# A change to a kernel

A Trainium2 kernel in raw Bass. Each change is traced through the code before it is run; then its result is given, and at the end why.

## The inputs

The reference program's inputs, by name, type and shape:

~~~text
x: float32 [32, 64, 256]
ctx_512: float32 [32, 1601, 64]
L0_xattn_Wq: float32 [256, 256]
L0_xattn_Wkv_expand: float32 [512, 64]
L0_xattn_Wout: float32 [256, 256]
L0_attn_Wq: float32 [256, 2048]
L0_attn_Wk: float32 [256, 512]
L0_attn_Wv: float32 [256, 512]
L0_attn_Wo: float32 [2048, 256]
L0_ffn_norm_w: float32 [256]
L0_ffn_w_gv: float32 [2048, 256]
L0_ffn_w_out: float32 [256, 1024]
~~~

## The kernel

This version passes the check below. Parts that the changes do not touch are left out, as marked.

~~~python
from contextlib import ExitStack
import numpy as np
import concourse.bass as bass
from concourse import mybir
F32 = mybir.dt.float32
F32R = mybir.dt.float32r
BF16 = mybir.dt.bfloat16
F16 = mybir.dt.float16
ALU = mybir.AluOpType
ACT = mybir.ActivationFunctionType
AX = mybir.AxisListType
ADD_ALL = bass.bass_isa.ReduceOp.add
P = 128
BATCH, SQ, D = 32, 64, 256
L = 64
ROWS = BATCH * SQ
TILES = ROWS // P
CT = 4
CHUNKS = TILES // CT
CR = CT * P
CB = CR // SQ
KD = D // P
XH, XD = 16, 16
OCT = 8
HQ = 4
XV = XD + 1
AH, AG, AD = 16, 4, 128
PAIRS = AH // 2
GH = AH // AG
FH = 4 * D
FK = FH // P
HALF = FH // 2
EPS = 1e-5
QB = 127.0
STEP, INV, WORTH = 0, 1, 2
BASE = 1536
ROUND = 1.5 * 2.0 ** 23 + 0x6600
PIECE = 512
U = 4
UNITS = TILES // 2
LATE = 3 * CT // 2 - 2
LAST = TILES - 1
SLOTS = 3 * CT
def build(nc, x, ctxT, x_wqT, x_wkT, x_wvT, x_woutT, a_wq, a_wk, a_wv, a_wo, f_norm, f_wgvT, f_woutT,
          c_ident, c_causal, c_cosq, c_cosk, out):
    es = ExitStack()
    with es:
        def sb(name, shape, dt=F32):
            return es.enter_context(nc.sbuf_tensor(name, shape, dt))
        def sem(name):
            return es.enter_context(nc.semaphore(name))
        xres = sb("xres", [P, TILES, D])
        ident = sb("ident", [P, P])
        ident_bf = sb("ident_bf", [P, P], BF16)
        ident_h = sb("ident_h", [P, P], F16)
        causal = sb("causal", [P, SQ])
        causal_bf = sb("causal_bf", [P, OCT * SQ], BF16)
# ... lines 58 to 88 left out
        with ExitStack() as p1:
            def sb1(name, shape, dt=F32):
                return p1.enter_context(nc.sbuf_tensor(name, shape, dt))
# ... lines 92 to 104 left out
        with ExitStack() as p2:
            def sb2(name, shape, dt=F32):
                return p2.enter_context(nc.sbuf_tensor(name, shape, dt))
# ... lines 108 to 119 left out
        with ExitStack() as p3:
            def sb3(name, shape, dt=F32):
                return p3.enter_context(nc.sbuf_tensor(name, shape, dt))
# ... lines 123 to 126 left out
        psum = es.enter_context(nc.psum_tensor("psum", [P, 8, 512], F32))
# ... lines 128 to 146 left out
        s_vone = sem("block_diagonal_v_steps")
        s_set_dve = sem("vector_set_up")
        s_psplit = sem("pool_split_steps")
# ... lines 150 to 164 left out
        p1_hn = sem("p1_rows_normalised")
# ... lines 166 to 175 left out
        p1_ke = sem("p1_k_in_sbuf")
        p1_ve = sem("p1_v_in_sbuf")
        p1_s = sem("p1_scores_ready")
        p1_mx = sem("p1_max_ready")
        p1_sh = sem("p1_scores_shifted")
# ... lines 181 to 244 left out
        def bank(i, n=1):
            return psum[:, i:i + n, :].rearrange("p b n -> p (b n)")
        def f32(ap):
            return ap.bitcast(F32)
        w_slices = [wgv[:, 0, :].bitcast(F32)[:, 0:2 * PIECE],
                    wdown[:, :, :].rearrange("p k n -> p (k n)").bitcast(F32)[:, 0:PIECE]]
        x_d = x.rearrange("(t p) c -> p t c", p=P)
        out_d = out.rearrange("(t p) c -> p t c", p=P)
        def has(c, o):
            return not isinstance(c, int) or 0 <= c * CT + o < TILES
        def attended(c, i, first):
            if i < 2:
                return [] if first else [(c - 1, AG - 1, i % 2)]
            return [(c, i // 2 - 1, i % 2)]
        def o_rows(t, s, e):
            return t[:, s, :, :].rearrange("p h (t e q) -> p e t h q", t=2, e=2)[:, e, :, :, :]
        def projected(c, i, first):
            if i < 3:
                return None if first else (c - 1, AG - 2 + (i + 1) // 2, (i + 1) % 2)
            return c, (i - 3) // 2, (i - 3) % 2
        def centred_at(d):
            return 3 * (d - LATE) - 2
        def rounded_at(d):
            return 3 * (d - LATE)
        def turned_at(d):
            return max(2, 3 * (d - LATE) + 1)
        def out_bank(t):
            return psum[:, 6 if t % 2 and t > turned_at(UNITS - 1) else 7, 0:D]
        def unit_banks(d):
            return 2 if d < LATE else 6
        def k_on_p(w):
            return w.rearrange("(k p) n -> p k n", p=P)
# ... lines 277 to 279 left out
        def cols(dram, sbuf_list, k, n0):
            return dram[:, k, n0:n0 + PIECE], [t[:, k, n0:n0 + PIECE] for t in sbuf_list]
# ... lines 282 to 284 left out
        N_Q_K_V = len(att_pieces)
# ... lines 286 to 291 left out
        N_ATT, N_MLP = len(att_pieces), len(mlp_pieces)
        CHUNK_PIECES = N_ATT // CHUNKS
        def low_bits(ap):
            return ap.bitcast(F16).rearrange("p (n two) -> p n two", two=2)[:, :, 0]
        def turn_rounded(dst, src):
            return nc.tensor.matmul(dst, low_bits(src), ident_h[:, :], start=True, stop=True)
        def transpose(dst, src, idn):
            return nc.tensor.matmul(dst, src, idn, start=True, stop=True, is_transpose=True)
        block = es.enter_context(nc.Block())
        @block.sync
        def _(sp):
            def load_x(c):
                sp.dma_start(xres[:, c * CT:(c + 1) * CT, :],
                             x_d[:, c * CT:(c + 1) * CT, :]).then_inc(s_x[c], 16)
            def load_piece(i):
                if i >= 2:
                    sp.wait_ge(s_pieceused, i - 1)
                dst, src = stage[:, i % 2, :], (att_pieces + mlp_pieces)[i][0]
                if len(src.shape) == 3:
                    dst = dst.rearrange("p (k n) -> p k n", k=src.shape[1])
                sp.dma_start(dst, src).then_inc(s_piece[i % 2], 16)
            def load_ctx(c):
                if c >= 2:
                    sp.wait_ge(p1_v, c - 1)
                for r in range(2):
                    sp.dma_start(ctx_c[r * L:(r + 1) * L, c % 2, :], ctxT[:, c * CR:(c + 1) * CR]).then_inc(s_ctx[c % 2], 16)
            def spread_k(c):
                sp.wait_ge(p1_ke, c + 1)
                if c == 1:
                    sp.wait_ge(s_kzero, 1)
                for half in range(2):
                    bs = slice(half * CB // 2, (half + 1) * CB // 2)
                    for h in range(OCT):
                        rows = slice(h * XD, (h + 1) * XD)
                        sp.dma_start(kbd[rows, c % 2, bs, :, h % HQ, :], kraw[rows, bs, :, :]).then_inc(p1_kbd[half], 16)
            def load_slices(c):
                if c >= 1:
                    sp.wait_ge(s_abs, c * 2)
                for w, flat in zip(w_slices, (gv_flat, fo_flat)):
                    n = w.shape[1]
                    sp.dma_start(w, flat[:, c * n:(c + 1) * n]).then_inc(s_fpiece, 16)
# ... lines 333 to 372 left out
        def _(pool):
            nc.gpsimd.memset(on_sb[:, 0, :], 0.0).then_inc(s_spare, 1)
            nc.gpsimd.memset(kbd[:, 1, :, :, :, :], 0.0).then_inc(s_kzero, 1)
            pool.wait_ge(s_power, 1)
            def inv_root(use, c, ready, n_uses=1):
                pool.wait_ge(s_mv, ready)
                sl = slice(c * CT, (c + 1) * CT)
                nc.gpsimd.tensor_tensor(rstd[:, use:use + n_uses, sl], veps[:, use:use + n_uses, sl],
                                        power[:, 0:n_uses * CT].rearrange("p (u t) -> p u t", u=n_uses),
                                        ALU.pow).then_inc(s_rstd, 1)
            def split(i):
                hi, lo = att_pieces[i][1]
                pool.wait_ge(s_piece[i % 2], 16 * (i // 2 + 1))
                nc.gpsimd.tensor_scalar(hi, stage[:, i % 2, :], 1.0, 0.0, ALU.mult, ALU.add).then_inc(s_psplit, 1)
                pool.wait_ge(s_psplit, i + 1)
                nc.gpsimd.tensor_tensor(lo, stage[:, i % 2, :], f32(hi), ALU.subtract).then_inc(s_pieceused, 1)
            for half, (ready, done) in enumerate(((s_mv0, s_rstd0), (s_mv, s_rstd))):
                pool.wait_ge(ready, 1)
                two = slice(2 * half, 2 * half + 2)
                nc.gpsimd.tensor_tensor(rstd[:, 0, two], veps[:, 0, two], power[:, 0:2], ALU.pow).then_inc(done, 1)
            for c in range(CHUNKS):
                for i in range(CHUNK_PIECES):
                    if i == 1 and c + 1 == CHUNKS:
                        pool.wait_ge(p2_hn, CT)
                    split(c * CHUNK_PIECES + i)
                    if i == (1 if c == 0 else 0) and c + 1 < CHUNKS:
                        inv_root(0, c + 1, max(2 * c, 1) + 1)
                        pool.wait_ge(p1_hn, (c + 2) * CT)
                    if i == 3 and c == 1:
                        inv_root(1, 0, 4)
            pool.wait_ge(p1_s, TILES)
            pool.wait_ge(s_abs, 2 * CHUNKS)
            nc.gpsimd.partition_all_reduce(wtot[:, :, :].rearrange("p w c -> p (w c)"),
                                           wabs[:, :, :].rearrange("p w c -> p (w c)"),
                                           P, ADD_ALL).then_inc(s_tot, 1)
            inv_root(1, 1, 6)
            pool.wait_ge(s_scale, 1)
            for i, (src, (dst,), which) in enumerate(mlp_pieces):
                n, b = N_ATT + i, (N_ATT + i) % 2
                if i == 6 or i == 8:
                    inv_root(1, i // 2 - 1, i // 2 + 4)
                pool.wait_ge(s_piece[b], 16 * (n // 2 + 1))
                st = stage[:, b, :]
                nc.gpsimd.tensor_scalar(st, st, winv[:, which:which + 1], 1.0,
                                        ALU.mult, ALU.min).then_inc(s_pq, 1)
                pool.wait_ge(s_pq, 2 * i + 1)
                nc.gpsimd.tensor_scalar(st, st, -1.0, ROUND, ALU.max, ALU.add).then_inc(s_pq, 1)
                pool.wait_ge(s_pq, 2 * i + 2)
                nc.gpsimd.tensor_scalar(dst, st, -ROUND, None, ALU.add).then_inc(s_pieceused, 1)
            pool.wait_ge(s_norm, 16)
            def round_half(t, h):
                pool.wait_ge(p3_f, 3 * t + 2)
                if t >= 2:
                    pool.wait_ge(p3_hT, t - 1)
                hs = slice(h * HALF, (h + 1) * HALF)
                nc.gpsimd.tensor_scalar(hidr[:, t % 2, hs], hid[:, t % 2, hs],
                                        rowf[:, t % U, INV:INV + 1], ROUND, ALU.mult, ALU.add).then_inc(p3_t3, 1)
            def add_rows(t):
                pool.wait_ge(p3_r, 2 * t + 2)
                pool.wait_ge(p3_ys, t + 1)
                nc.gpsimd.tensor_tensor(xres[:, t, :], xres[:, t, :], ys[:, t % 2, :], ALU.add).then_inc(p3_y, 1)
            def weigh_rows(t):
                pool.wait_ge(p3_n, t + 1)
                nc.gpsimd.tensor_tensor(u_sb[:, t % 2, :], u_sb[:, t % 2, :], norm_w[:, :],
                                        ALU.mult).then_inc(p3_u, 1)
            def normalise_residual(t):
                nc.gpsimd.tensor_scalar(ln_sb[:, t % 2, :], xres[:, t, :], mv[:, t, 0:1], rstd[:, 2, t:t + 1],
                                        ALU.subtract, ALU.mult).then_inc(p3_r, 1)
            def add_residual(t):
                pool.wait_ge(p3_r, 2 * t + 1)
                nc.gpsimd.tensor_tensor(xres[:, t, :], xres[:, t, :], ln_sb[:, t % 2, :],
                                        ALU.add).then_inc(p3_r, 1)
# ... lines 445 to 472 left out
        def _(act):
# ... lines 474 to 478 left out
            nc.scalar.preload_act_table(ACT.Exp)
            def k_heads(c, banks, bs, heads):
                for h in heads:
                    last = nc.scalar.activation(
                        kbd[:, c % 2, bs, :, h, :].rearrange("p b m k -> p m b k"),
                        bank(banks, 2).rearrange("p (m b k) -> p m b k", m=KD, b=CB)[:, :, bs, :],
                        ACT.Identity, scale=own[:, h:h + 1])
                return last
            def k_front(c):
                act.wait_ge(p1_k, c + 1)
                if c >= 2:
                    for half in range(2):
                        act.wait_ge(p1_kbd[half], (c - 1) * OCT * 16)
                nc.scalar.copy(kraw[:, :, :, :].rearrange("p b m k -> p m b k"),
                               bank(2, 2).rearrange("p (m b k) -> p m b k", m=KD, b=CB)).then_inc(p1_ke, 1)
            def v_front(c, banks=2):
                act.wait_ge(p1_v, c + 1)
                if has(c, -1):
                    act.wait_ge(p1_o, c * CT)
                else:
                    act.wait_ge(s_vone, 2)
                for e in range(2):
                    rows = slice(e * SQ, (e + 1) * SQ)
                    last = nc.scalar.copy(
                        vbd[rows, :, :, e, 0:XD],
                        psum[rows, banks:banks + 2, :].rearrange("p c (b g v) -> p (c b) g v", b=CB // 2, g=OCT))
                last.then_inc(p1_ve, 1)
            def h_front(c):
                act.wait_ge(p1_hT, c + 1)
                nc.scalar.copy(hT_hi[:, :, :], bank(2, 2)).then_inc(p1_hi, 1)
            def h_front_2(c, banks=0):
                act.wait_ge(p2_hT, c + 1)
                nc.scalar.copy(hT_hi[:, :, :], bank(banks, 2)).then_inc(p2_hi, 1)
            def q_front(c):
                act.wait_ge(p1_q, c + 1)
                nc.scalar.mul(qT_sb[:, :], bank(2, 2), XD ** -0.5).then_inc(p1_qe, 1)
            def evacuate_probs(c, o):
                act.wait_ge(p1_pT, c * CT + o + 1)
                nc.scalar.copy(pT_sb[:, o % 2, :], bank(4, 2)).then_inc(p1_pe, 1)
            def evacuate_oT(c, o):
                act.wait_ge(p1_oT, c * CT + o + 1)
                nc.scalar.copy(xoT[:, :, :], psum[:, 7, D:2 * D]).then_inc(p1_oe, 1)
            def phase_1(c, more):
                for j in range(CT):
                    if has(c, j - 1):
                        evacuate_probs(c, j - 1)
                    if has(c, j - 2):
                        evacuate_oT(c, j - 2)
                    if j == 2 and more:
                        h_front(c + 1)
                    if j == 1 and not more:
                        h_front_2(0, banks=2)
                    act.wait_ge(p1_sh, c * CT + j + 1)
                    nc.scalar.activation(sc_sb[:, j % 2, :], sc_sb[:, j % 2, :],
                                         ACT.Exp).then_inc(p1_p, 1)
                    if j == 1 and more:
                        k_front(c + 1)
                    if j == 3 and more:
                        q_front(c + 1)
                    if j == 0 and has(c, -1):
                        v_front(c)
            def first_h(half, turned, done):
                rows = slice(half * 2 * P, (half + 1) * 2 * P)
                act.wait_ge(turned, 1)
                nc.scalar.copy(hT_hi[:, :, rows], bank(2 + half).rearrange("p (k r) -> p k r", k=KD)).then_inc(done, 1)
            def first_q(half, projected, done):
                rows = slice(half * 2 * P, (half + 1) * 2 * P)
                act.wait_ge(projected, 1)
                nc.scalar.mul(qT1[:, :, rows], bank(6 + half).rearrange("p (m r) -> p m r", m=KD),
                              XD ** -0.5).then_inc(done, 1)
            act.wait_ge(s_wq, 16)
            nc.scalar.copy(xwq_hi[:, :, :], xwq_raw).then_inc(s_wqhi, 1)
# ... lines 551 to 554 left out
            first_h(0, p1_hT0, p1_hi0)
            first_h(1, p1_hT, p1_hi)
            k_heads(0, 4, early, (2, 3)).then_inc(p1_ke0, 1)
            first_q(0, p1_q0, p1_qe0)
            first_q(1, p1_q, p1_qe)
            k_heads(0, 4, late, range(HQ)).then_inc(p1_ke, 1)
            v_front(0, banks=2)
            phase_1(0, True)
            for it in range(1, CHUNKS - 1):
                phase_1(it, True)
            phase_1(CHUNKS - 1, False)
            evacuate_probs(CHUNKS - 1, CT - 1)
            evacuate_oT(CHUNKS - 1, CT - 2)
            evacuate_oT(CHUNKS - 1, CT - 1)
            def v_front(c, j):
                act.wait_ge(p2_v, c * CT + j + 1)
                nc.scalar.copy(v_hi[:, j, :], bank(j % 2)).then_inc(p2_vh, 1)
            def evacuate_o(c, g, s, e):
                act.wait_ge(p2_o, (c * AG + g) * 2 + s + 1)
                nc.scalar.copy(o_rows(oT_hi, s, e),
                               bank(4 + e).rearrange("p (t h q) -> p t h q", t=2, h=GH)).then_inc(p2_oh, 1)
            def sum_slices(c):
                act.wait_ge(s_fpiece, c * 32 + 32)
                for i, w in enumerate(w_slices):
                    nc.scalar.activation(w, w, ACT.Abs, accum_out=wabs[:, i, c:c + 1]).then_inc(s_abs, 1)
# ... lines 580 to 589 left out
            def evacuate_unit(d):
                act.wait_ge(p3_qT, d + 1)
                t = 2 * d % SLOTS
                if 2 * d >= SLOTS:
                    act.wait_ge(p3_gv, 2 * (t + 2))
                nc.scalar.activation(uT_sb[:, t:t + 2, :], bank(unit_banks(d)), ACT.Identity,
                                     bias=unround_bias[:, 0:1]).then_inc(p3_qe, 1)
            def gate(t, h):
                act.wait_ge(p3_gv, 2 * t + h + 1)
                if t >= 1:
                    act.wait_ge(p3_h, 2 * t + h - 1)
                nc.scalar.activation(silu[:, h, :], bank(2 * h), ACT.Silu,
                                     scale=rowx[:, WORTH, t:t + 1]).then_inc(p3_sg, 1)
            def round_hidden():
                t = LAST
                act.wait_ge(p3_f, 3 * t + 2)
                act.wait_ge(p3_hT, t - 1)
                nc.scalar.activation(hidr[:, t % 2, 0:HALF], hid[:, t % 2, 0:HALF], ACT.Identity,
                                     bias=round_bias[:, 0:1],
                                     scale=rowf[:, t % U, INV:INV + 1]).then_inc(p3_t2, 1)
# ... lines 610 to 619 left out
            def scale_output(t):
                act.wait_ge(p3_o, t + 1)
                act.wait_ge(p3_f, 3 * t + 3)
                if t >= 2:
                    act.wait_ge(p3_y, t - 1)
                nc.scalar.activation(ys[:, t % 2, :], out_bank(t), ACT.Copy,
                                     scale=rowf[:, t % U, WORTH:WORTH + 1]).then_inc(p3_ys, 1)
# ... lines 627 to 685 left out
        def _(dve):
# ... lines 687 to 689 left out
            def chunk_stats(use, first, n):
                tile_stats(first)
                joined_stats(use, first, n)
            def tile_stats(first):
                for j in range(CT):
                    nc.vector.bn_stats(bn[:, j, :], xres[:, first + j, :]).then_inc(s_stat, 1)
            def joined_stats(use, first, n):
                dve.wait_ge(s_stat, n * 2 * CT + CT)
                nc.vector.memset(carrier[:, 0:1], 0.0)
                for j in range(CT):
                    nc.vector.bn_aggr(mv_c[:, j, :], bn[:, j, :]).then_inc(s_stat, 1)
                dve.wait_ge(s_stat, (n + 1) * 2 * CT)
                nc.vector.tensor_scalar(veps[:, use, bass.ds(first, CT)], mv_c[:, :, 1],
                                        1.0, EPS, ALU.mult, ALU.add)
                if use == 2:
                    nc.vector.tensor_scalar(veps[:, 3, bass.ds(first, CT)], mv_c[:, :, 1],
                                            1.0 + EPS, EPS * EPS, ALU.mult, ALU.add)
                nc.vector.tensor_scalar(mv[:, bass.ds(first, CT), :], mv_c[:, :, :],
                                        1.0, None, ALU.mult).then_inc(s_mv, 1)
            def normalise(use, it, done):
                for j in range(CT):
                    nc.vector.tensor_scalar(hn[:, j, :], xres[:, it * CT + j, :],
                                            mv[:, it * CT + j, 0:1], rstd[:, use, bass.ds(it * CT + j, 1)],
                                            ALU.subtract, ALU.mult).then_inc(done, 1)
            def per_head(ap, n):
                return ap.unsqueeze(2).to_broadcast([P, ap.shape[1], n])
            def low_half(hi_ready, lo_ready, banks, c):
                dve.wait_ge(hi_ready, c + 1)
                nc.vector.tensor_tensor(hT_lo[:, :, :].rearrange("p k r -> p (k r)"), bank(banks, 2),
                                        f32(hT_hi[:, :, :]).rearrange("p k r -> p (k r)"),
                                        ALU.subtract).then_inc(lo_ready, 1)
            def normalise_o(c, o):
                n, i = c * CT + o, o % 2
                pv = psum[:, 6, 0:XH * XV].rearrange("p (h v) -> p h v", h=XH)
                dve.wait_ge(p1_o, n + 1)
                nc.vector.reciprocal(small[:, 2 + i, :], pv[:, :, XD]).then_inc(p1_rc, 1)
                dve.wait_ge(p1_rc, n + 1)
                nc.vector.tensor_tensor(on_sb[:, i, :].rearrange("p (h v) -> p h v", h=XH),
                                        pv[:, :, 0:XD], per_head(small[:, 2 + i, :], XD),
                                        ALU.mult).then_inc(p1_on, 1)
            def add_cross(c, o):
                n = c * CT + o
                dve.wait_ge(p1_y, n + 1)
                nc.vector.tensor_tensor(xres[:, n, :], xres[:, n, :], psum[:, 7, 0:D],
                                        ALU.add).then_inc(p1_x, 1)
            def new_rows_stats(c, n):
                dve.wait_ge(p1_x, c * CT + CT)
                nc.vector.memset(carrier[:, 1:2], 0.0)
                chunk_stats(1, c * CT, n)
            def per_batch(cos):
                return cos[:, :].unsqueeze(1).to_broadcast([P, CB, SQ])
            def evacuate_k(c, g, banks=0):
                dve.wait_ge(p2_k, c * AG + g + 1)
                nc.vector.tensor_tensor(kT[:, g, :].rearrange("p (b k) -> p b k", b=CB),
                                        bank(banks + g % 2).rearrange("p (b k) -> p b k", b=CB),
                                        per_batch(cosk), ALU.mult).then_inc(p2_ke, 1)
            def evacuate_q(c, h):
                dve.wait_ge(p2_q, c * AH + h + 1)
                nc.vector.tensor_tensor(qT2[:, h % 2, :, :],
                                        bank(h % 2).rearrange("p (b k) -> p b k", b=CB),
                                        per_batch(cosq), ALU.mult).then_inc(p2_qe, 1)
            def phase_1(c, more):
                first = not has(c, -1)
                for j in range(CT):
                    n, i = c * CT + j, j % 2
                    s = sc_sb[:, i, :].rearrange("p (h k) -> p h k", h=XH)
                    ps = bank(0, 2).rearrange("p (h k) -> p h k", h=XH)
                    dve.wait_ge(p1_s, n + 1)
                    nc.vector.tensor_reduce(small[:, i, :], ps, AX.X, ALU.max).then_inc(p1_mx, 1)
                    dve.wait_ge(p1_mx, n + 1)
                    nc.vector.tensor_tensor(s, ps, per_head(small[:, i, :], SQ),
                                            ALU.subtract).then_inc(p1_sh, 1)
                    if j == 0 and more:
                        dve.wait_ge(s_x[c + 1], 16)
                        nc.vector.memset(carrier[:, 4 + c:5 + c], 0.0)
                        tile_stats(c * CT + CT)
                    if j == 0 and more:
                        joined_stats(0, c * CT + CT, 1 if first else 2 * c)
                    if has(c, j - 2):
                        add_cross(c, j - 2)
                    if j == 1 and more:
                        dve.wait_ge(s_rstd, 2 if first else 2 * c + 1)
                        normalise(0, c + 1, p1_hn)
                    if j == 2 and more:
                        low_half(p1_hi, p1_lo, 2, c + 1)
                    if j == 0 and not more:
                        dve.wait_ge(s_rstd, CHUNKS)
                        normalise(1, 0, p2_hn)
                    if j == 1 and not more:
                        low_half(p2_hi, p2_lo, 2, 0)
                    if j >= 2 and not more:
                        evacuate_k(0, j - 2, banks=2)
                    if has(c, j - 1):
                        normalise_o(c, j - 1)
                    if j == 3 and c == 1:
                        new_rows_stats(0, 3)
            def first_stats(half, loaded, steps, ready):
                two = slice(2 * half, 2 * half + 2)
                dve.wait_ge(loaded, 16)
                for j in (2 * half, 2 * half + 1):
                    nc.vector.bn_stats(bn[:, j, :], xres[:, j, :]).then_inc(steps, 2)
                dve.wait_ge(steps, CT)
                nc.vector.memset(carrier[:, 3:4], 0.0)
                for j in (2 * half, 2 * half + 1):
                    nc.vector.bn_aggr(mv_c[:, j, :], bn[:, j, :]).then_inc(steps, 2)
                dve.wait_ge(steps, 2 * CT)
                nc.vector.tensor_scalar(veps[:, 0, two], mv_c[:, two, 1], 1.0, EPS, ALU.mult, ALU.add)
                nc.vector.tensor_scalar(mv[:, two, :], mv_c[:, two, :], 1.0, None, ALU.mult).then_inc(ready, 1)
            def first_normalise(half, ready):
                dve.wait_ge(ready, 1)
                for j in (2 * half, 2 * half + 1):
                    nc.vector.tensor_scalar(hn[:, j, :], xres[:, j, :], mv[:, j, 0:1], rstd[:, 0, j:j + 1],
                                            ALU.subtract, ALU.mult).then_inc(p1_hn, 1)
            def first_low(half, hi_ready, lo_ready):
                rows = slice(half * 2 * P, (half + 1) * 2 * P)
                dve.wait_ge(hi_ready, 1)
                nc.vector.tensor_tensor(hT_lo[:, :, rows], bank(2 + half).rearrange("p (k r) -> p k r", k=KD),
                                        f32(hT_hi[:, :, rows]), ALU.subtract).then_inc(lo_ready, 1)
            first_stats(0, s_x0, s_stat0, s_mv0)
            first_normalise(0, s_rstd0)
# ... lines 810 to 817 left out
            first_low(0, p1_hi0, p1_lo0)
            first_low(1, p1_hi, p1_lo)
            nc.vector.tensor_copy(ident_bf[:, :], ident[:, :])
            dve.wait_ge(s_const, 16 * 3)
            nc.vector.tensor_copy(causal_bf[:, :].rearrange("p (h k) -> p h k", h=OCT),
                                  causal[:, :].unsqueeze(1).to_broadcast([P, OCT, SQ])).then_inc(s_set_dve, 1)
            nc.vector.memset(vbd[:, :, :, :, :], 0.0).then_inc(s_vone, 1)
            dve.wait_ge(s_vone, 1)
            nc.vector.memset(vbd[0:SQ, :, :, 0, XD:XV], 1.0)
            nc.vector.memset(vbd[SQ:P, :, :, 1, XD:XV], 1.0).then_inc(s_vone, 1)
            phase_1(0, True)
            for it in range(1, CHUNKS - 1):
                phase_1(it, True)
            phase_1(CHUNKS - 1, False)
            evacuate_q(0, 0)
            normalise_o(CHUNKS - 1, CT - 1)
            add_cross(CHUNKS - 1, CT - 2)
            evacuate_q(0, 1)
            def o_low(c, g, s, e):
                dve.wait_ge(p2_oh, (c * AG + g) * CT + 2 * s + e + 1)
                nc.vector.tensor_tensor(o_rows(oT_lo, s, e),
                                        bank(4 + e).rearrange("p (t h q) -> p t h q", t=2, h=GH),
                                        f32(o_rows(oT_hi, s, e)), ALU.subtract).then_inc(p2_ol, 1)
            def v_low(c, j):
                dve.wait_ge(p2_vh, c * CT + j + 1)
                nc.vector.tensor_tensor(v_lo[:, j, :], bank(j % 2), f32(v_hi[:, j, :]),
                                        ALU.subtract).then_inc(p2_ve, 1)
            def probs_low(c, i):
                dve.wait_ge(p2_ph, c * PAIRS + i + 1)
                ns = slice((i % 2) * P, (i % 2 + 1) * P)
                nc.vector.tensor_tensor(pT2_lo[:, i // 2 % 2, :, ns], bank(2).rearrange("p (t n) -> p t n", t=CT),
                                        f32(pT2_hi[:, i // 2 % 2, :, ns]), ALU.subtract).then_inc(p2_pe, 1)
# ... lines 850 to 860 left out
            def update_residual(c, half):
                dve.wait_ge(p2_y, 2 * c + half + 1)
                for j in (2 * half, 2 * half + 1):
                    n = c * CT + j
                    nc.vector.tensor_tensor(xres[:, n, :], xres[:, n, :],
                                            psum[:, 6 + j // 2, (j % 2) * D:(j % 2 + 1) * D],
                                            ALU.add).then_inc(p2_x, 1)
            def mlp_stats(c):
                dve.wait_ge(p2_x, c * CT + CT)
                nc.vector.memset(carrier[:, 2:3], 0.0)
                chunk_stats(2, c * CT, c + 2 * CHUNKS)
            def centre_unit(d):
                dve.wait_ge(s_rstd, d * 2 // CT + 2 * CHUNKS + 1)
                if d >= 1:
                    dve.wait_ge(p3_t, 2 * d)
                for i in range(2):
                    t = 2 * d + i
                    nc.vector.tensor_scalar(u_sb[:, i, :], xres[:, t, :], mv[:, t, 0:1],
                                            rstd[:, 3, t:t + 1], ALU.subtract,
                                            ALU.mult).then_inc(p3_n, 1)
# ... lines 881 to 893 left out
            def hidden(t, h):
                dve.wait_ge(p3_sg, 2 * t + h + 1)
                if t >= 2:
                    dve.wait_ge(p3_t3, 2 * (t - 1))
                hs = slice(h * HALF, (h + 1) * HALF)
                nc.vector.scalar_tensor_tensor(hid[:, t % 2, hs], bank(2 * h + 1), rowx[:, WORTH, t:t + 1],
                                               silu[:, h, :], ALU.mult, ALU.mult).then_inc(p3_h, 1)
            def hidden_max(t):
                dve.wait_ge(p3_h, 2 * t + 2)
                nc.vector.tensor_reduce(rowf[:, t % U, STEP:STEP + 1], hid[:, t % 2, :],
                                        AX.X, ALU.max, apply_absolute_value=True).then_inc(p3_hm, 1)
# ... lines 905 to 913 left out
            def evacuate_last():
                dve.wait_ge(p3_hT, LAST + 2)
                dve.wait_ge(p3_o, LAST - 1)
                nc.vector.tensor_scalar(hidT[:, LAST % 2, HALF:FH], bank(5), -float(BASE), None,
                                        ALU.add).then_inc(p3_he2, 1)
            def finish(t):
                dve.wait_ge(p3_o, t + 1)
                dve.wait_ge(p3_r, 2 * t + 2)
                dve.wait_ge(p3_f, 3 * t + 3)
                dve.wait_ge(p3_y, t)
                nc.vector.scalar_tensor_tensor(xres[:, t, :], out_bank(t), rowf[:, t % U, WORTH:WORTH + 1],
                                               xres[:, t, :], ALU.mult, ALU.add).then_inc(p3_y, 1)
# ... lines 926 to 942 left out
            def phase_2(c, first, more):
                sc = s2_sb.rearrange("p (b k) -> p b k", b=CB)
                ps = bank(3).rearrange("p (b k) -> p b k", b=CB)
                for i in range(PAIRS):
# ... lines 947 to 950 left out
                    dve.wait_ge(p2_s, n + 1)
                    nc.vector.tensor_reduce(small[:, 4, 0:CB], ps, AX.X, ALU.max).then_inc(p2_mx, 1)
                    dve.wait_ge(p2_mx, n + 1)
                    nc.vector.tensor_tensor(sc, ps, per_head(small[:, 4, 0:CB], SQ),
# ... lines 955 to 1045 left out
        def _(pe):
            def three_passes(dst, w_hi, w_lo, m_hi, m_lo, k, nk=KD):
                nc.tensor.matmul(dst, w_hi, m_hi, start=k == 0, stop=False)
                nc.tensor.matmul(dst, w_lo, m_hi, start=False, stop=False)
                return nc.tensor.matmul(dst, w_hi, m_lo, start=False, stop=k == nk - 1)
            def transpose_rows(c, banks, normalised, done):
                for j in range(CT):
                    pe.wait_ge(normalised, c * CT + j + 1)
                    for k in range(KD):
                        last = transpose(psum[:, banks + k, j * P:(j + 1) * P], hn[:, j, k * P:(k + 1) * P],
                                         ident[:, :])
                last.then_inc(done, 1)
            def k_front(c, banks=2):
                pe.wait_ge(s_ctx[c % 2], (c // 2 + 1) * 16 * 2)
                for m in range(KD):
                    rows = slice(m * L, (m + 1) * L)
                    last = nc.tensor.matmul(bank(banks + m), xwk[rows, m * P:(m + 1) * P], ctx_c[rows, c % 2, :],
                                            start=True, stop=True)
                last.then_inc(p1_k, 1)
            def v_front(c, banks=2):
                w_par = xwv[:, :].rearrange("p (g e v) -> p e g v", e=2, v=XD)
                for q in range(CB // 2):
                    for r in range(2):
                        b, rows = r * (CB // 2) + q, slice(r * L, (r + 1) * L)
                        for e in range(2):
                            last = nc.tensor.matmul(
                                psum[e * SQ:(e + 1) * SQ, banks + r, q * P:(q + 1) * P],
                                ctx_c[rows, c % 2, b * SQ:(b + 1) * SQ], w_par[rows, e, :, :], start=True, stop=True,
                                skip_group_check=True)
                last.then_inc(p1_v, 1)
            def q_front(c):
                pe.wait_ge(p1_lo, c + 1)
                for m in range(KD):
                    ms = slice(m * P, (m + 1) * P)
                    for k in range(KD):
                        last = three_passes(bank(2 + m), xwq_hi[:, k, ms], xwq_lo[:, k, ms],
                                            hT_hi[:, k, :], hT_lo[:, k, :], k)
                last.then_inc(p1_q, 1)
            def transpose_probs(c, o):
                n = c * CT + o
                pe.wait_ge(p1_p, n + 1)
                if has(c, o - 1):
                    pe.wait_ge(p1_pe, n)
                else:
                    pe.wait_ge(p1_ve, 1)
                for g in range(OCT):
                    last = transpose(psum[:, 4 + g // 4, (g % 4) * P:(g % 4 + 1) * P],
                                     sc_sb[:, o % 2, g * P:(g + 1) * P], ident[:, :])
                last.then_inc(p1_pT, 1)
            def attend(c, o):
                n = c * CT + o
                pe.wait_ge(p1_pe, n + 1)
                if o == 0:
                    pe.wait_ge(p1_ve, c + 1)
                if has(c, o - 1):
                    pe.wait_ge(p1_on, n)
                for g in range(OCT):
                    for e in range(2):
                        last = nc.tensor.matmul(
                            psum[e * SQ:(e + 1) * SQ, 6, g * 2 * XV:(g + 1) * 2 * XV],
                            pT_sb[:, o % 2, g * P + e * SQ:g * P + (e + 1) * SQ],
                            vbd[:, 2 * (o % CT) + e, g, :, :].rearrange("p e v -> p (e v)"),
                            start=True, stop=True, skip_group_check=True)
                last.then_inc(p1_o, 1)
            def transpose_o(c, o):
                n = c * CT + o
                pe.wait_ge(p1_on, n + 1)
                if has(c, o - 1):
                    pe.wait_ge(p1_x, n)
                for k in range(KD):
                    last = transpose(psum[:, 7, D + k * P:D + (k + 1) * P],
                                     on_sb[:, o % 2, k * P:(k + 1) * P], ident[:, :])
                last.then_inc(p1_oT, 1)
            def project(c, o):
                pe.wait_ge(p1_oe, c * CT + o + 1)
                if c == 0 and o == 0:
                    pe.wait_ge(s_wout, 16 * KD)
                for k in range(KD):
                    last = nc.tensor.matmul(psum[:, 7, 0:D], xoT[:, k, :], xwout[:, k, :],
                                            start=k == 0, stop=k == KD - 1)
                last.then_inc(p1_y, 1)
            def k_front_2(c, g, banks=0):
                if c == 0 and g >= 2:
                    pe.wait_ge(p2_qe, g + 5)
                elif g >= 2:
                    pe.wait_ge(p2_ke, c * AG + g - 1)
                else:
                    pe.wait_ge(p2_lo, c + 1)
                gs = slice(g * AD, (g + 1) * AD)
                for k in range(KD):
                    last = three_passes(bank(banks + g % 2), wkv_hi[:, 0, k, gs], wkv_lo[:, 0, k, gs],
                                        hT_hi[:, k, :], hT_lo[:, k, :], k)
                last.then_inc(p2_k, 1)
            def v_front_2(c, j):
                pe.wait_ge(p2_qe, c * AH + j + 3)
                rs = slice(j * P, (j + 1) * P)
                for k in range(KD):
                    last = three_passes(bank(j % 2), hT_hi[:, k, rs], hT_lo[:, k, rs],
                                        wkv_hi[:, 1, k, :], wkv_lo[:, 1, k, :], k)
                last.then_inc(p2_v, 1)
            def project_q(c, h):
                if h < 2 and c == 0:
                    pe.wait_ge(p1_sh, TILES)
                elif h < 2 or (c == 0 and h in (8, 9)):
                    pe.wait_ge(p2_ke, c * AG + h % 8 + 3)
# ... lines 1151 to 1158 left out
                last.then_inc(p2_q, 1)
            def phase_1(c, more):
                for j in range(CT):
                    n = c * CT + j
                    if j == 0 and c == 0:
                        pe.wait_ge(p1_qe0, 1)
                    elif j == 0 or (j == 2 and c == 0):
                        pe.wait_ge(p1_qe, c + 1)
                    if j == 0 and c == 0:
                        pe.wait_ge(p1_ke0, 1)
                    elif j == 2 and c == 0:
                        pe.wait_ge(p1_ke, 1)
                    elif j % 2 == 0:
                        pe.wait_ge(p1_kbd[j // 2], c * OCT * 16)
                    if has(c, j - 1):
                        pe.wait_ge(p1_sh, n)
                    for r in range(2):
                        rows = slice(r * SQ, (r + 1) * SQ)
                        for e in range(2):
                            nc.tensor.matmul(psum[e * SQ:(e + 1) * SQ, r, :], ident_bf[rows, rows], causal_bf[rows, :],
                                             start=True, stop=False, skip_group_check=True)
                    for m in range(KD):
                        for r in range(2):
                            rows = slice(r * SQ, (r + 1) * SQ)
                            for e in range(2):
                                b = 2 * j + e
                                last = nc.tensor.matmul(
                                    psum[e * SQ:(e + 1) * SQ, r, m * HQ * SQ:(m + 1) * HQ * SQ],
                                    qT1[rows, m, b * SQ:(b + 1) * SQ],
                                    kbd[rows, c % 2, b, m, :, :].rearrange("p h k -> p (h k)"), start=False, stop=True,
                                    skip_group_check=True)
                    last.then_inc(p1_s, 1)
                    if c == 0 and j == 0:
                        pe.wait_ge(s_wv, 16 * 2 * KD)
                        v_front(0, banks=2)
                    if has(c, j - 1):
                        transpose_probs(c, j - 1)
                    if has(c, j - 2):
                        transpose_o(c, j - 2)
                    if j == 0 and has(c, -1):
                        v_front(c)
                    if j == 1 and more:
                        pe.wait_ge(p1_ve, c + 1)
                        k_front(c + 1)
                    if j == 2 and more:
                        pe.wait_ge(p1_ke, c + 2)
                        transpose_rows(c + 1, 2, p1_hn, p1_hT)
                    if j == 3 and more:
                        q_front(c + 1)
                    if j == 1 and not more:
                        pe.wait_ge(p1_ve, c + 1)
                        transpose_rows(0, 2, p2_hn, p2_hT)
                    if j >= 2 and not more:
                        if j == 2:
                            pe.wait_ge(s_pieceused, N_Q_K_V)
                        k_front_2(0, j - 2, banks=2)
                    if has(c, j - 2):
                        project(c, j - 2)
                    if has(c, j - 1):
                        attend(c, j - 1)
            spare = on_sb[:, 0, :].bitcast(BF16)
            pe.wait_ge(s_spare, 1)
            for _ in range(16):
                nc.tensor.matmul(bank(7), spare[:, 0:P], spare[:, :], start=True, stop=True)
            pe.wait_ge(s_wk, 16 * 2)
            k_front(0, banks=4)
            def first_rows(half, done):
                for j in (2 * half, 2 * half + 1):
                    pe.wait_ge(p1_hn, j + 1)
                    for k in range(KD):
                        last = transpose(psum[:, 2 + half, k * 2 * P + (j % 2) * P:k * 2 * P + (j % 2 + 1) * P],
                                         hn[:, j, k * P:(k + 1) * P], ident[:, :])
                last.then_inc(done, 1)
            def first_q(half, ready, done):
                rows = slice(half * 2 * P, (half + 1) * 2 * P)
                pe.wait_ge(ready, 1)
                for m in range(KD):
                    ms = slice(m * P, (m + 1) * P)
                    for k in range(KD):
                        last = three_passes(psum[:, 6 + half, m * 2 * P:(m + 1) * 2 * P], xwq_hi[:, k, ms],
                                            xwq_lo[:, k, ms], hT_hi[:, k, rows], hT_lo[:, k, rows], k)
                last.then_inc(done, 1)
# ... lines 1241 to 1243 left out
                nc.tensor.matmul(bank(7), spare[:, 0:P], spare[:, :], start=True, stop=True)
            first_rows(1, p1_hT)
            pe.wait_ge(s_set_dve, 2)
            first_q(0, p1_lo0, p1_q0)
            first_q(1, p1_lo, p1_q)
            pe.wait_ge(s_set_dve, 3)
            pe.wait_ge(s_vone, 2)
            phase_1(0, True)
            for it in range(1, CHUNKS - 1):
                phase_1(it, True)
            phase_1(CHUNKS - 1, False)
            transpose_probs(CHUNKS - 1, CT - 1)
            transpose_o(CHUNKS - 1, CT - 2)
# ... lines 1257 to 1453 left out
def _constants():
    f32 = np.float32
    keys, parts = np.arange(SQ), np.arange(P)
    causal = np.where(keys[None, :] <= (parts % SQ)[:, None], 0.0, -(2.0 - 2.0 ** -7) * 2.0 ** 127).astype(f32)
    inv = (f32(1.0) / f32(10000.0) ** (np.arange(0, AD, 2, dtype=f32) / f32(AD))).astype(f32)
    freqs = keys.astype(f32)[None, :] * np.concatenate([inv, inv])[:, None]
    cos = np.cos(freqs).astype(f32)
    return {"c_ident": np.eye(P, dtype=f32), "c_causal": causal, "c_cosq": cos,
            "c_cosk": (cos * f32(2.0 * AD ** -0.5)).astype(f32)}
def kernel(x, ctx_512, L0_xattn_Wq, L0_xattn_Wkv_expand, L0_xattn_Wout, L0_attn_Wq, L0_attn_Wk, L0_attn_Wv,
# ... lines 1464 to 1485 left out
    args = [nc.dram_tensor(k, v.shape, F32, kind="ExternalInput").ap() for k, v in arrays.items()]
    out = nc.dram_tensor("out", (ROWS, D), F32, kind="ExternalOutput").ap()
# ... lines 1488 to 1491 left out
~~~

## The check

Each version is built for the chip and then run in the instruction-level simulator with its race detector on. The run must end, and the outputs must be finite and agree with the reference within bounds. A version can fail by a data race, a semaphore race, a deadlock, NaN or inf, wrong values, a read of memory that it has not written, or a refusal by the build. The simulator fills memory that was never written with NaN and refuses most reads of bytes that still belong to an earlier tile. The race detector takes semaphore waits and drains, with what follows from them, as order. Queue order serves between TensorE's matmuls and transposes, except in the row-tile case below; on another engine it does not order a compute instruction's write after an earlier compute instruction's read, whatever the distance. It also counts as data races, when nothing orders them, two engines on one PSUM bank and 32-partition quadrant, reads included; two matmuls from different row tiles of one tiling mode into one bank and quadrant; and two Pool instructions in which different Q7 cores both read or both write the same 16 partitions, the cores being counted from each operand's start partition. A wait on an engine's compute instruction covers its earlier compute instructions. Most reads of SBUF or PSUM bytes last written under another tensor's name are refused, padding included.

## Change 1, to the kernel above

~~~diff
--- before.py
+++ after.py
@@ -250,6 +250,8 @@
                     wdown[:, :, :].rearrange("p k n -> p (k n)").bitcast(F32)[:, 0:PIECE]]
         x_d = x.rearrange("(t p) c -> p t c", p=P)
         out_d = out.rearrange("(t p) c -> p t c", p=P)
+        def score_banks(c, j):
+            return 6 if c == 0 and j == 1 else 0
         def has(c, o):
             return not isinstance(c, int) or 0 <= c * CT + o < TILES
         def attended(c, i, first):
@@ -390,12 +392,19 @@
                 pool.wait_ge(ready, 1)
                 two = slice(2 * half, 2 * half + 2)
                 nc.gpsimd.tensor_tensor(rstd[:, 0, two], veps[:, 0, two], power[:, 0:2], ALU.pow).then_inc(done, 1)
+            pool.wait_ge(p1_hn, CT)
+            nc.gpsimd.memset(vbd[:, :, :, :, :], 0.0).then_inc(s_vone, 1)
+            pool.wait_ge(s_vone, 1)
+            nc.gpsimd.memset(vbd[0:SQ, :, :, 0, XD:XV], 1.0).then_inc(s_vone, 1)
+            pool.wait_ge(s_vone, 2)
+            nc.gpsimd.memset(vbd[SQ:P, :, :, 1, XD:XV], 1.0).then_inc(s_vone, 1)
+            pool.wait_ge(s_vone, 3)
             for c in range(CHUNKS):
                 for i in range(CHUNK_PIECES):
                     if i == 1 and c + 1 == CHUNKS:
                         pool.wait_ge(p2_hn, CT)
                     split(c * CHUNK_PIECES + i)
-                    if i == (1 if c == 0 else 0) and c + 1 < CHUNKS:
+                    if i == 0 and c + 1 < CHUNKS:
                         inv_root(0, c + 1, max(2 * c, 1) + 1)
                         pool.wait_ge(p1_hn, (c + 2) * CT)
                     if i == 3 and c == 1:
@@ -496,7 +505,7 @@
                 if has(c, -1):
                     act.wait_ge(p1_o, c * CT)
                 else:
-                    act.wait_ge(s_vone, 2)
+                    act.wait_ge(s_vone, 3)
                 for e in range(2):
                     rows = slice(e * SQ, (e + 1) * SQ)
                     last = nc.scalar.copy(
@@ -520,22 +529,22 @@
                 nc.scalar.copy(xoT[:, :, :], psum[:, 7, D:2 * D]).then_inc(p1_oe, 1)
             def phase_1(c, more):
                 for j in range(CT):
+                    if has(c, j - 2):
+                        evacuate_oT(c, j - 2)
                     if has(c, j - 1):
                         evacuate_probs(c, j - 1)
-                    if has(c, j - 2):
-                        evacuate_oT(c, j - 2)
-                    if j == 2 and more:
-                        h_front(c + 1)
-                    if j == 1 and not more:
-                        h_front_2(0, banks=2)
                     act.wait_ge(p1_sh, c * CT + j + 1)
                     nc.scalar.activation(sc_sb[:, j % 2, :], sc_sb[:, j % 2, :],
                                          ACT.Exp).then_inc(p1_p, 1)
                     if j == 1 and more:
                         k_front(c + 1)
+                    if j == 2 and more:
+                        h_front(c + 1)
+                    if j == 1 and not more:
+                        h_front_2(0, banks=2)
                     if j == 3 and more:
                         q_front(c + 1)
-                    if j == 0 and has(c, -1):
+                    if j == 0:
                         v_front(c)
             def first_h(half, turned, done):
                 rows = slice(half * 2 * P, (half + 1) * 2 * P)
@@ -558,7 +567,6 @@
             first_q(0, p1_q0, p1_qe0)
             first_q(1, p1_q, p1_qe)
             k_heads(0, 4, late, range(HQ)).then_inc(p1_ke, 1)
-            v_front(0, banks=2)
             phase_1(0, True)
             for it in range(1, CHUNKS - 1):
                 phase_1(it, True)
@@ -753,7 +761,7 @@
                 for j in range(CT):
                     n, i = c * CT + j, j % 2
                     s = sc_sb[:, i, :].rearrange("p (h k) -> p h k", h=XH)
-                    ps = bank(0, 2).rearrange("p (h k) -> p h k", h=XH)
+                    ps = bank(score_banks(c, j), 2).rearrange("p (h k) -> p h k", h=XH)
                     dve.wait_ge(p1_s, n + 1)
                     nc.vector.tensor_reduce(small[:, i, :], ps, AX.X, ALU.max).then_inc(p1_mx, 1)
                     dve.wait_ge(p1_mx, n + 1)
@@ -763,10 +771,12 @@
                         dve.wait_ge(s_x[c + 1], 16)
                         nc.vector.memset(carrier[:, 4 + c:5 + c], 0.0)
                         tile_stats(c * CT + CT)
+                    if has(c, j - 1):
+                        normalise_o(c, j - 1)
+                    if has(c, j - 2):
+                        add_cross(c, j - 2)
                     if j == 0 and more:
                         joined_stats(0, c * CT + CT, 1 if first else 2 * c)
-                    if has(c, j - 2):
-                        add_cross(c, j - 2)
                     if j == 1 and more:
                         dve.wait_ge(s_rstd, 2 if first else 2 * c + 1)
                         normalise(0, c + 1, p1_hn)
@@ -779,8 +789,6 @@
                         low_half(p2_hi, p2_lo, 2, 0)
                     if j >= 2 and not more:
                         evacuate_k(0, j - 2, banks=2)
-                    if has(c, j - 1):
-                        normalise_o(c, j - 1)
                     if j == 3 and c == 1:
                         new_rows_stats(0, 3)
             def first_stats(half, loaded, steps, ready):
@@ -821,10 +829,6 @@
             dve.wait_ge(s_const, 16 * 3)
             nc.vector.tensor_copy(causal_bf[:, :].rearrange("p (h k) -> p h k", h=OCT),
                                   causal[:, :].unsqueeze(1).to_broadcast([P, OCT, SQ])).then_inc(s_set_dve, 1)
-            nc.vector.memset(vbd[:, :, :, :, :], 0.0).then_inc(s_vone, 1)
-            dve.wait_ge(s_vone, 1)
-            nc.vector.memset(vbd[0:SQ, :, :, 0, XD:XV], 1.0)
-            nc.vector.memset(vbd[SQ:P, :, :, 1, XD:XV], 1.0).then_inc(s_vone, 1)
             phase_1(0, True)
             for it in range(1, CHUNKS - 1):
                 phase_1(it, True)
@@ -1087,7 +1091,7 @@
                 if has(c, o - 1):
                     pe.wait_ge(p1_pe, n)
                 else:
-                    pe.wait_ge(p1_ve, 1)
+                    pe.wait_ge(p1_ke, 1)
                 for g in range(OCT):
                     last = transpose(psum[:, 4 + g // 4, (g % 4) * P:(g % 4 + 1) * P],
                                      sc_sb[:, o % 2, g * P:(g + 1) * P], ident[:, :])
@@ -1099,6 +1103,8 @@
                     pe.wait_ge(p1_ve, c + 1)
                 if has(c, o - 1):
                     pe.wait_ge(p1_on, n)
+                elif c == 0:
+                    pe.wait_ge(p1_sh, 2)
                 for g in range(OCT):
                     for e in range(2):
                         last = nc.tensor.matmul(
@@ -1162,7 +1168,7 @@
                     n = c * CT + j
                     if j == 0 and c == 0:
                         pe.wait_ge(p1_qe0, 1)
-                    elif j == 0 or (j == 2 and c == 0):
+                    elif j == 0 or (j == 1 and c == 0):
                         pe.wait_ge(p1_qe, c + 1)
                     if j == 0 and c == 0:
                         pe.wait_ge(p1_ke0, 1)
@@ -1170,12 +1176,16 @@
                         pe.wait_ge(p1_ke, 1)
                     elif j % 2 == 0:
                         pe.wait_ge(p1_kbd[j // 2], c * OCT * 16)
-                    if has(c, j - 1):
+                    if has(c, j - 1) and c == 0 and j == 2:
+                        pe.wait_ge(p1_sh, 1)
+                    elif has(c, j - 1) and not (c == 0 and j == 1):
                         pe.wait_ge(p1_sh, n)
+                    sb = score_banks(c, j)
                     for r in range(2):
                         rows = slice(r * SQ, (r + 1) * SQ)
                         for e in range(2):
-                            nc.tensor.matmul(psum[e * SQ:(e + 1) * SQ, r, :], ident_bf[rows, rows], causal_bf[rows, :],
+                            nc.tensor.matmul(psum[e * SQ:(e + 1) * SQ, sb + r, :], ident_bf[rows, rows],
+                                             causal_bf[rows, :],
                                              start=True, stop=False, skip_group_check=True)
                     for m in range(KD):
                         for r in range(2):
@@ -1183,18 +1193,18 @@
                             for e in range(2):
                                 b = 2 * j + e
                                 last = nc.tensor.matmul(
-                                    psum[e * SQ:(e + 1) * SQ, r, m * HQ * SQ:(m + 1) * HQ * SQ],
+                                    psum[e * SQ:(e + 1) * SQ, sb + r, m * HQ * SQ:(m + 1) * HQ * SQ],
                                     qT1[rows, m, b * SQ:(b + 1) * SQ],
                                     kbd[rows, c % 2, b, m, :, :].rearrange("p h k -> p (h k)"), start=False, stop=True,
                                     skip_group_check=True)
                     last.then_inc(p1_s, 1)
-                    if c == 0 and j == 0:
+                    if c == 0 and j == 1:
                         pe.wait_ge(s_wv, 16 * 2 * KD)
                         v_front(0, banks=2)
+                    if has(c, j - 2):
+                        transpose_o(c, j - 2)
                     if has(c, j - 1):
                         transpose_probs(c, j - 1)
-                    if has(c, j - 2):
-                        transpose_o(c, j - 2)
                     if j == 0 and has(c, -1):
                         v_front(c)
                     if j == 1 and more:
@@ -1212,10 +1222,10 @@
                         if j == 2:
                             pe.wait_ge(s_pieceused, N_Q_K_V)
                         k_front_2(0, j - 2, banks=2)
+                    if has(c, j - 1):
+                        attend(c, j - 1)
                     if has(c, j - 2):
                         project(c, j - 2)
-                    if has(c, j - 1):
-                        attend(c, j - 1)
             spare = on_sb[:, 0, :].bitcast(BF16)
             pe.wait_ge(s_spare, 1)
             for _ in range(16):
@@ -1247,7 +1257,6 @@
             first_q(0, p1_lo0, p1_q0)
             first_q(1, p1_lo, p1_q)
             pe.wait_ge(s_set_dve, 3)
-            pe.wait_ge(s_vone, 2)
             phase_1(0, True)
             for it in range(1, CHUNKS - 1):
                 phase_1(it, True)
~~~

### Trace

1. Hunks in order.
 - `score_banks(c, j)`: scores of c=0, j=1 go to banks 6 and 7, all others to 0 and 1.
 - Pool: `p1_hn` wait, three `vbd` memsets raising `s_vone` to 3; `inv_root` for chunk 1 moves from i=1 to i=0.
 - ACT: `v_front` waits `s_vone` 3; `evacuate_oT` precedes `evacuate_probs`; `h_front` and `h_front_2` follow the Exp; `v_front(0)` moves inside `phase_1`.
 - DVE: `ps` uses `score_banks`; `normalise_o` and `add_cross` move ahead of `joined_stats` and `normalise`; `vbd` memsets go.
 - PE: `transpose_probs` of tile 0 waits `p1_ke`; `attend` of tile 0 waits `p1_sh` 2; `p1_qe` moves to j=1; `p1_sh` waits change for tiles 1 and 2; `v_front(0)` moves to j=1; `transpose_o` precedes `transpose_probs`, `attend` precedes `project`; `s_vone` wait removed.

2. Names and operands. In PE's `phase_1`, `sb` is a local integer hiding the outer `sb`, which that function never calls. `sb + r` is 6 or 7, within 8 banks. Every `c` passed is a Python int. The memsets write SBUF only, legal for Pool.

3. Do the three memsets race between Q7 cores? The third starts at partition 64, so cores counted from there differ from those of the full memset. `pool.wait_ge(s_vone, 1)` and then `2` put each after the former's completion, and `3` closes the last. The Trainium skill asks for exactly such a completion wait between Pool instructions whose cores differ.

4. Who orders `vbd` for readers? ACT writes it after `act.wait_ge(s_vone, 3)` and raises `p1_ve`. PE reads it in `attend(0,0)` after `p1_ve` 1. The removed PE wait is covered through ACT. For c>=1, the `p1_o` wait orders ACT's write after the old chunk's last attend.

5. Can Pool's new wait block start-up? `p1_hn` 4 needs `s_rstd0` and `s_rstd`, raised by the loop just above it. The increments of `s_vone` come only from Pool in printed code, in order, so no semaphore ambiguity appears.

6. What else did DVE's removed `s_vone` wait order? It followed the causal copy and `first_low`. PE waits `s_set_dve` 3 before its scores, and DVE's first reduction waits `p1_s` 1, so those completions reach DVE again.

7. Banks 6 and 7 at tile 1: who used them? `first_q` wrote both and ACT read both. PE waits `p1_qe` 1 at j=1, the second half's increment, which covers ACT's earlier first half. That wait also serves j=2's query rows. Kbd for batches 2 and 3 belongs to the first half, under `p1_ke0`, as before. Row tile r writes only bank 6+r; the earlier `first_q` matmuls are full-height and have been waited for.

8. When are 6 and 7 overwritten? `attend(0,0)` writes bank 6 after `pe.wait_ge(p1_sh, 2)`, raised by DVE's last read of tile 1. `transpose_o(0,0)` writes bank 7 after `p1_on` 1, also later on PE than that same wait. `project` follows. Both are clear.

9. Banks 0 and 1. Tile 2 waits `p1_sh` 1, enough since tile 0 was their last user. Tile 3 waits 3, chunk 1's tile 4 waits 4. `small[:,0]` at tile 2 follows the read at tile 0 through `p1_sh` 1 and `p1_s` 3. Tile 3 reuses `small[:,1]` with `p1_sh` 3 before `p1_s` 4. `sc_sb[:,0]` at tile 2: `transpose_probs(0,0)` is issued on PE before scores 2, and matmuls complete in program order, so `p1_s` 3 covers that read.

10. Banks 4 and 5 at `transpose_probs(0,0)`: ACT's last K head read raises `p1_ke` 1, covering its earlier ones. Should a DVE read sit in unseen lines 810 to 817, `p1_p` 1 follows `p1_sh` 1 and therefore it. Banks 2 and 3 for `v_front(0)`: `p1_lo` follows both ACT and DVE reads; `k_front(1)` waits `p1_ve` 1.

11. Chunk 0 by hand.
 - j=0: PE gives `p1_s` 1; DVE `p1_sh` 1, statistics, `s_mv` 2; ACT Exp gives `p1_p` 1, then waits `p1_v` 1.
 - j=1: PE scores give `p1_s` 2 without DVE, then `p1_v` 1, then `p1_pT` 1; ACT gives `p1_ve` 1, `p1_pe` 1. PE `k_front(1)` gives `p1_k` 2, then `attend` has `p1_pe` 1, `p1_ve` 1, `p1_sh` 2 and gives `p1_o` 1. DVE does `normalise_o`, then `normalise` with `s_rstd` 2.
 - j=2: PE gives `p1_s` 3, `p1_oT` 1, `p1_pT` 2, then the row transposes with `p1_ke` 2 and `p1_hn` 8. ACT evacuates o, probs, runs Exp and `h_front`. PE attends, projects; DVE adds and then makes `hT_lo`.
 - j=3: `transpose_o(0,1)` finds `p1_on` 2 and `p1_x` 1; `q_front` finds `p1_lo` 2. No cycle.

12. Does the earlier Pool block starve SP? Pool now stops after one split until `p1_hn` 8, and that now depends on `attend(0,0)`, hence on ctx for chunk 1 and `s_wv`. `load_piece(3)` waits `s_pieceused` 2. SP's issue order lies in lines 333 to 372, left out; the printed lines show no cycle.

13. Middle trip, c=1, j=0: PE waits `p1_qe` 2, `p1_kbd[0]` 128, `p1_sh` 4. `transpose_o(0,2)` needs `p1_on` 3 and `p1_x` 2, both done at DVE's previous j=3. `v_front(1)`, then `attend(0,3)` with `p1_pe` 4 and `p1_on` 3, then `project`. ACT's order o, probs, Exp, v matches. New-row statistics at j=3 need `p1_x` 4, reached at j=1. Pool's `s_rstd` runs 2, 3, 4, 5 as DVE expects.

14. Last chunk, c=3: j=1 has PE `transpose_rows(0, 2, ...)` after `p1_ve` 4, ACT `h_front_2` after Exp, DVE `low_half` after its additions; `attend` needs neither. j=2: `k_front_2` waits `p2_lo` 1, and `evacuate_k` follows DVE's `add_cross`. The tail needs `p1_on` 15 and `p1_x` 14, met at j=3.

15. Reused buffers under the swapped order: `on_sb` for o is rewritten after attend o, later on PE than `transpose_o(o-2)`; `xoT` after `transpose_o(o)`, later than `project(o-1)`; bank 7 through `p1_x` and `p1_oe`; `pT_sb` through `p1_pT`. `small[:, 2+i]` is ordered by `attend`'s `p1_on` wait.

16. Weighing: no fault is found in the printed lines. The riskiest access is tile 1's scores in banks 6 and 7, closed by `p1_qe` before and `pe.wait_ge(p1_sh, 2)` after. What remains is the unseen SP order against Pool's earlier stop, which would give a deadlock. The forecast is a pass.

Verdict before the run: it passes the check (chance of passing: 84 in 100).

### Result

The version passed the check. It also gave the right result on a Trainium2 chip.

## Why change 1 passed

A near version failed with a data race:

~~~text
RaceCondition: Serialization hazard (Pool instruction with Q7 core 0 writing SBUF partitions 64-79 then Pool instruction with Q7 core 4 writing SBUF partitions 64-79): the earlier instruction is Pool instruction #12 and engine Pool is only synchronized with Pool instructions through #10 when the current instruction issues; two Q7 cores both reading, or both writing, the same 16 SBUF partitions at the same time can corrupt data and hang the Pool engine (seen on trn2 hardware). Make the Pool engine wait for the earlier instruction's completion before it issues the current one.
Earlier instruction:
[cut]
~~~

From that version to this one:

~~~diff
--- before.py
+++ after.py
@@ -396,6 +396,8 @@
             nc.gpsimd.memset(vbd[:, :, :, :, :], 0.0).then_inc(s_vone, 1)
             pool.wait_ge(s_vone, 1)
-            nc.gpsimd.memset(vbd[0:SQ, :, :, 0, XD:XV], 1.0)
+            nc.gpsimd.memset(vbd[0:SQ, :, :, 0, XD:XV], 1.0).then_inc(s_vone, 1)
+            pool.wait_ge(s_vone, 2)
             nc.gpsimd.memset(vbd[SQ:P, :, :, 1, XD:XV], 1.0).then_inc(s_vone, 1)
+            pool.wait_ge(s_vone, 3)
             for c in range(CHUNKS):
                 for i in range(CHUNK_PIECES):
@@ -504,5 +506,5 @@
                     act.wait_ge(p1_o, c * CT)
                 else:
-                    act.wait_ge(s_vone, 2)
+                    act.wait_ge(s_vone, 3)
                 for e in range(2):
                     rows = slice(e * SQ, (e + 1) * SQ)
~~~

The result holds most narrowly in the block that moves the `vbd` memsets to Pool. The Q7 cores are counted from each operand's start partition. So in `nc.gpsimd.memset(vbd[SQ:P, :, :, 1, XD:XV], 1.0)`, which starts at 64, core 0 writes partitions 64-79. The next Pool compute instruction is the first split's `tensor_scalar`, whose operand starts at 0, so there core 4 writes 64-79. Its own `pool.wait_ge(s_piece[i % 2], ...)` waits for a DMA, not for Pool.

The line that keeps the version right is `pool.wait_ge(s_vone, 3)`. The near version ended the block without it. Its message names core 0 and then core 4 writing 64-79, with the earlier instruction #12 and synchronisation only through #10. That fits `pool.wait_ge(s_vone, 1)` covering the full memset as #10 and the start-64 memset being #12. The pair is likely, since the message is cut.

The rule comes from the message: two different Q7 cores both reading, or both writing, the same 16 partitions need a completion wait or an explicit drain between them. `pool.wait_ge(s_vone, 2)` separates no such pair: cores 0-3 write 0-63, then cores 0-3 write 64-127. The extra increment raises the final count to 3, and the ACT wait follows it. In the kernel before the change these memsets ran on `nc.vector`, so no Q7 cores took part.

The trace in hindsight. The forecast was right. Step 3 decided it: it counted cores from partition 64 and had `3` close the last memset. It never named the following split, the likely second party in the near version.

Step 3 is false in "asks for exactly such a completion wait": the skill page asks it for a Pool instruction that reads partitions a different core wrote. These memsets read nothing, and the write-write rule is the message's.

The final step's "riskiest access", banks 6 and 7, is in fact closed, as that step says, by the `p1_qe` and `p1_sh` waits. Step 12 left SP's order open and step 10 the unseen DVE lines; the pass settles both for this version in the simulator, and the chip run gave the right result. Step 7's batches 2 and 3 of `kbd` rested on the unprinted `early`.

To carry over. When memsets of partition sub-ranges move to Pool, count the Q7 cores from each operand's start partition, also for the next Pool instruction after the block, and look for a wait on the last memset's completion before it, even where the tensors differ.
